# A change to a kernel

A Trainium2 kernel in raw Bass. Each change is traced through the code before it is run; then its result is given, and at the end why.

## The inputs

From the reference program:

~~~python
kernel_name = 'mk_dlrm_tower_d1_rec_r8_18cb6b'
~~~

The reference program's inputs, by name, type and shape:

~~~text
dense_ctx: float32 [2048, 16]
ids: int32 [2048, 32]
tbl_0: float32 [125000, 16]
tbl_1: float32 [12500, 16]
tbl_2: float32 [1000, 16]
tbl_3: float32 [1000, 16]
tbl_4: float32 [12500, 16]
tbl_5: float32 [1250, 16]
tbl_6: float32 [125000, 16]
tbl_7: float32 [12500, 16]
tbl_8: float32 [1000, 16]
tbl_9: float32 [1250, 16]
tbl_10: float32 [1250, 16]
tbl_11: float32 [1000, 16]
tbl_12: float32 [1250, 16]
tbl_13: float32 [1250, 16]
tbl_14: float32 [1250, 16]
tbl_15: float32 [125000, 16]
tbl_16: float32 [1000, 16]
tbl_17: float32 [125000, 16]
tbl_18: float32 [1250, 16]
tbl_19: float32 [12500, 16]
tbl_20: float32 [12500, 16]
tbl_21: float32 [1000, 16]
tbl_22: float32 [1000, 16]
tbl_23: float32 [12500, 16]
tbl_24: float32 [125000, 16]
tbl_25: float32 [12500, 16]
tbl_26: float32 [1250, 16]
tbl_27: float32 [1250, 16]
tbl_28: float32 [1000, 16]
tbl_29: float32 [125000, 16]
tbl_30: float32 [1000, 16]
tbl_31: float32 [12500, 16]
W_top1: float32 [208, 512]
b_top1: float32 [512]
W_top2: float32 [512, 256]
b_top2: float32 [256]
W_top3: float32 [256, 1]
L0_rec_W0: float32 [32, 32, 64]
L0_rec_W1: float32 [32, 64, 64]
L0_rec_W2: float32 [32, 64, 64]
~~~

## The kernel

This version passes the check below. Lines that stand in the diff are not repeated here, as marked.

~~~python
from contextlib import ExitStack
import concourse.bass as bass
import numpy as np
from concourse import mybir
FP32 = mybir.dt.float32
F32R = mybir.dt.float32r
I32 = mybir.dt.int32
U32 = mybir.dt.uint32
ACT = mybir.ActivationFunctionType
ALU = mybir.AluOpType
AX = mybir.AxisListType
B, M, D, K = 2048, 32, 16, 64
NB = 128
BT = B // NB
BLK = 512
PAIRS = B * D // (2 * BLK)
H1, H2 = 512, 256
# ... lines 18 to 36 stand in the diff
def within(x, low, high):
    return not is_int(x) or low <= x <= high
class Step:
    def __init__(self, c, k):
        self.c, self.k = c, k
        self.s = UNROLL * c + (STEP0 + k)
        self.b = 2 * c + (STEP0 + k) // 2
        self.odd = (STEP0 + k) % 2
        first = is_int(self.s) and self.s < 2
        per = PREP + MLP + 2 * SQUARES
        self.event = self.b * per + PREP + SQUARES + (self.odd * SQUARES) - (0 if first else MLP)
    def of_parity(self, d):
        return self.c + ((STEP0 + self.k) // 2 + d) // 2 + 1
    def pair_parity(self, d):
# ... lines 51 to 75 stand in the diff
    for s in range(STEP0):
        one_step(None, peeled(s))
    with eng.Fori(0, LOOPS) as c:
        for k in range(UNROLL):
# ... lines 80 to 90 stand in the diff
        def sb(name, shape, dt=FP32):
            return ctx.enter_context(nc.sbuf_tensor(name, shape, dt))
        def pb(name, shape):
            return ctx.enter_context(nc.psum_tensor(name, shape, FP32))
# ... lines 95 to 110 stand in the diff
        wt_b = sb("wt_b", [128, H1])
        wt_c = sb("wt_c", [ND + 1, H1])
# ... lines 113 to 120 stand in the diff
        x0 = [sb(f"x0_{i}", [128, D * NB], F32R) for i in range(2)]
# ... lines 122 to 136 stand in the diff
        s_ids = [sem(f"ids_loaded{i}") for i in range(2)]
        s_const = sem("consts_loaded")
        s_w0 = sem("w0_loaded")
        s_w12 = sem("w12_loaded")
        s_wtop = sem("wtop_loaded")
        s_gather = sem("gathered")
        s_go = sem("gather_may_start")
        s_sel = sem("selectors_ready")
        s_ones = sem("ones_ready")
        s_prep = sem("w0_steps")
        s_u = sem("u_ready")
        s_dtr = sem("dense_transposed")
        s_dt = sem("dense_t_ready")
        s_high = sem("high_ready")
        s_low = sem("low_ready")
        s_ev = sem("event_ready")
        s_taken = sem("event_taken")
# ... lines 154 to 165 stand in the diff
        def w0_pieces():
            for s in range(M // 2 + 1):
                t, p = s // 4, 32 * (s % 4)
                for lo, hi, wrap in ((0, M - s, 0), (M - s, M, M)):
                    if hi == lo:
                        continue
                    first = lo * M + lo + s - wrap
                    n = hi - lo
                    yield (w0_mh[p + lo:p + hi, t, :], w0_flat[first:first + (M + 1) * (n - 1) + 1:M + 1, :])
                    if 0 < s < M // 2:
                        first = (lo + s - wrap) * M + lo
                        yield (w0_hm[p + lo:p + hi, t, :],
                               w0_flat[first:first + (M + 1) * (n - 1) + 1:M + 1, :])
        W0_DMAS = len(list(w0_pieces())) + 2
        block = ctx.enter_context(nc.Block())
        @block.sync
        def _(sp):
            def load_ids(b, par):
                sp.dma_start(idx[par][:, :], ids[bass.ds(b * NB, NB), :]).then_inc(s_ids[par], 16)
            load_ids(0, 0)
            load_ids(1, 1)
            sp.dma_start(dense_in[:, :, 0:ND], dense.rearrange("(t p) f -> p t f", p=NB)).then_inc(s_const, 16)
            sp.dma_start(ident[:, :], identity).then_inc(s_const, 16)
            sp.dma_start(rows_raw[:, :, :], sel_rows).then_inc(s_const, 16)
            sp.dma_start(sums_raw[:, :, :], sel_sums).then_inc(s_const, 16)
            for l, w in ((1, w1), (2, w2)):
                for mi in range(2):
                    sp.dma_start(wk[l][64 * mi:64 * mi + 64, :, :],
                                 w.rearrange("(i two) h k -> two h i k", two=2)[mi]).then_inc(s_w12, 16)
            sp.dma_start(wt_a[:, :], w_top1[0:2 * K, :]).then_inc(s_wtop, 16)
            for h in range(2):
                sp.dma_start(wt_b[64 * h:64 * h + 64, :], w_top1[2 * K:3 * K, :]).then_inc(s_wtop, 16)
            sp.dma_start(wt_c[0:ND, :], w_top1[3 * K:3 * K + ND, :]).then_inc(s_wtop, 16)
            sp.dma_start(wt_c[ND:ND + 1, :], b_top1.rearrange("(a n) -> a n", a=1)).then_inc(s_wtop, 16)
            sp.dma_start(wt2[:, :, :], w_top2.rearrange("(k p) n -> p k n", p=128)).then_inc(s_wtop, 16)
            sp.dma_start(wt3[:, :], w_top3.rearrange("(k p) n -> p (k n)", p=128),
                         allow_slow_non_contiguous=True).then_inc(s_wtop, 16)
            sp.dma_start(bt2[:, :], b_top2.rearrange("(k p) -> p k", p=128),
                         allow_slow_non_contiguous=True).then_inc(s_wtop, 16)
            sp.wait_ge(s_gather, 16 * M)
            load_ids(2, 0)
            def tile_traffic(b, par, load):
                if load:
                    sp.wait_ge(s_gather, 16 * M * (b + 2))
                    load_ids(b + 3, 1 - par)
                sp.wait_ge(s_y, b + 1)
                sp.dma_start(out.rearrange("b one -> one b")[:, bass.ds(b * NB, NB)], y[:, bass.ds(b * NB, NB)])\
                    .then_inc(s_out, 16)
            with sp.Fori(0, BT - 4, 2) as b:
                tile_traffic(b, 0, True)
                tile_traffic(b + 1, 1, True)
            for b in range(BT - 4, BT):
                tile_traffic(b, b % 2, b + 3 < BT)
            sp.wait_ge(s_out, 16 * BT)
        @block.gpsimd
        def _(pool):
            def gather(b, par, nth, lo, hi):
                if lo == 0:
                    pool.wait_ge(s_ids[par], 16 * nth)
                    if not is_int(b) or b > 0:
                        pool.wait_ge(s_low, b)
                        pool.wait_ge(s_high, b)
                pool.sem_inc(s_go, 1)
                for m in range(lo, hi):
                    pool.indirect_dma_start(
                        emb[:, m, :], None, tables[m],
                        bass.IndirectOffsetOnAxis(ap=idx[par][:, m:m + 1].bitcast(U32), axis=0)
                    ).then_inc(s_gather, 16)
            def z_of_layer(l, pair, pp, tp, b):
                p = 64 * l
                a_half, b_half = xk[l][pp][0][0:p, :], xk[l][pp][1][0:p, :]
                pool.wait_ge(s_x[l], pair + 1)
# ... lines 238 to 257 stand in the diff
                pool.wait_ge(s_zr, 3 * b + 2)
                pool.tensor_tensor(zr12[0:64, :], zh[1][:, 0:NB], zh[1][:, NB:2 * NB], ALU.add).then_inc(s_zr, 1)
                pool.wait_ge(s_zr, 3 * b + 3)
            pool.memset(dense_in[:, :, ND:ND + 1], 1.0).then_inc(s_ones, 1)
            gather(0, 0, 1, 0, M)
            gather(1, 1, 1, 0, M // 2)
            z_of_layer(1, 0, 0, 0, 0)
            def one_step(c, st):
                s, b = st.s, st.b
                if st.odd:
                    if within(b, 1, BT):
                        z_reduce(b - 1, st.tile_parity(-2))
                    if within(b, 0, BT - 3):
                        gather(b + 2, st.tile_parity(), st.of_parity(2), 0, M // 2)
                else:
                    if within(b, 2, BT):
# ... lines 274 to 283 stand in the diff
        @block.scalar
        def _(act):
            for dst, src in w0_pieces():
                act.dma_start(dst, src).then_inc(s_w0, 16)
            act.dma_start(w0_rows[:, :, :], w0).then_inc(s_w0, 16)
            act.dma_start(w0_cols[:, :, :], w0.rearrange("m h k -> h m k")).then_inc(s_w0, 16)
            def split_high(b):
                act.wait_ge(s_gather, 16 * M * (b + 1))
                nc.scalar.copy(parts[:, :, :, 0, :],
                               emb[:, :, :].rearrange("p m d -> p d m").unsqueeze(2)
                               .to_broadcast([128, D, 2, M])).then_inc(s_high, 1)
            def prep_event(e, n, tp):
                act.wait_ge(s_ev, e + 1)
                nc.scalar.copy(x0[tp][:, n * BLK:(n + 1) * BLK], exch[:, :]).then_inc(s_taken, 1)
            def square_event(e, t, half, pair):
                p = 128 if t < SHIFT_TILES - 1 else 32
                if t >= 2:
                    act.wait_ge(s_l0, SHIFT_TILES * pair + t - 1)
                elif not is_int(pair) or pair > 0:
# ... lines 303 to 333 stand in the diff
                    nc.scalar.activation(h1[:, :, :], exch[:, :].rearrange("p (m b) -> p m b", b=NB),
                                         ACT.Relu).then_inc(s_taken, 1)
                elif n == 1:
                    for j in range(H2 // 128):
                        last = nc.scalar.activation(h2[:, j, :], exch[:, j * NB:(j + 1) * NB], ACT.Relu,
                                                    bias=bt2[:, j:j + 1])
                    last.then_inc(s_taken, 1)
                else:
                    nc.scalar.copy(y[:, bass.ds(b * NB, NB)], exch[0:1, 0:NB]).then_inc(s_taken, 1)
                    act.wait_ge(s_taken, e + 1)
                    act.sem_inc(s_y, 1)
            split_high(0)
            for n in range(PREP):
                prep_event(n, n, 0)
# ... lines 348 to 358 stand in the diff
                    if slot in SQ_SLOT and within(s, 0, PAIRS - 2):
# ... lines 360 to 379 stand in the diff
        @block.vector
        def _(dve):
            dve.wait_ge(s_const, 16 * 4)
            nc.vector.tensor_copy(rows[:, :, :], rows_raw[:, :, :]).then_inc(s_sel, 1)
            nc.vector.tensor_copy(sums[:, :, :], sums_raw[:, :, :]).then_inc(s_sel, 1)
            dve.wait_ge(s_w0, 16 * W0_DMAS)
            nc.vector.tensor_reduce(w0_sum[:, 0, :], w0_rows[:, :, :].rearrange("p h k -> p k h"), AX.X,
                                    ALU.add).then_inc(s_prep, 1)
            nc.vector.tensor_reduce(w0_sum[:, 1, :], w0_cols[:, :, :].rearrange("p h k -> p k h"), AX.X,
                                    ALU.add).then_inc(s_prep, 1)
            dve.wait_ge(s_prep, 2)
            nc.vector.tensor_tensor(w0_sum[:, 2, :], w0_sum[:, 0, :], w0_sum[:, 1, :], ALU.add).then_inc(s_prep, 1)
            dve.wait_ge(s_prep, 3)
            nc.vector.scalar_tensor_tensor(out=w0_hm[0:M, 0, :], in0=w0_mh[0:M, 0, :], scalar=3.0,
                                           in1=w0_sum[:, 2, :], op0=ALU.mult, op1=ALU.subtract).then_inc(s_prep, 1)
            dve.wait_ge(s_prep, 4)
            nc.vector.tensor_tensor(w0_pair[:, :, :], w0_mh[:, 0:4, :], w0_hm[:, :, :], ALU.add).then_inc(s_prep, 1)
            dve.wait_ge(s_prep, 5)
# ... lines 398 to 404 stand in the diff
                nc.vector.tensor_tensor(parts[:, :, :, 1, :],
                                        emb[:, :, :].rearrange("p m d -> p d m").unsqueeze(2)
# ... lines 407 to 433 stand in the diff
            mm = nc.tensor.matmul
            def exchange(e):
                if not (is_int(e) and e == 0):
                    pe.wait_ge(s_taken, e)
            def prep_event(e, n, tp, b):
                exchange(e)
                if n == 0:
                    pe.wait_ge(s_low, b + 1)
                for i in range(4):
                    last = nc.tensor.transpose(
                        exch[:, i * NB:(i + 1) * NB],
                        parts[:, 4 * n + i, :, :, :].rearrange("p a b m -> p (a b m)").bitcast(FP32), ident[:, :])
                last.then_inc(s_ev, 1)
            def square_event(e, t, half, pp, tp):
                exchange(e)
                c = pp * 2 * BLK + half * BLK
                mm(exch[:, :], sums[:, t, :], x0[tp][0:64, c:c + BLK], start=True, stop=True).then_inc(s_ev, 1)
            def l0_tile(e_b, t, pair):
                p = 128 if t < SHIFT_TILES - 1 else M
                pe.wait_ge(s_taken, e_b + 1)
                if t == 0 and not (is_int(pair) and pair == 0):
                    pe.wait_ge(s_x[1], pair)
                for half in range(2):
# ... lines 457 to 490 stand in the diff
                exchange(e)
                for j in range(H2 // 128):
                    for k in range(H1 // 128):
                        last = mm(exch[:, j * NB:(j + 1) * NB], wt2[:, k, j * 128:(j + 1) * 128], h1[:, k, :],
                                  start=k == 0, stop=k == H1 // 128 - 1)
                last.then_inc(s_ev, 1)
            def mlp3(e):
                exchange(e)
                for k in range(H2 // 128):
                    last = mm(exch[0:1, 0:NB], wt3[:, k:k + 1], h2[:, k, :], start=k == 0, stop=k == H2 // 128 - 1)
                last.then_inc(s_ev, 1)
            pe.wait_ge(s_const, 16 * 4)
            pe.wait_ge(s_ones, 1)
            for b in range(BT):
                last = nc.tensor.transpose(wide[0:ND + 1, b // 8, b // 4 % 2, (b % 4) * NB:(b % 4 + 1) * NB],
                                           dense_in[:, b, :], ident[:, :])
            last.then_inc(s_dtr, 1)
            for n in range(PREP):
                prep_event(n, n, 0, 0)
            pe.wait_ge(s_sel, 2)
            pe.wait_ge(s_u, 2)
            for t in range(SHIFT_TILES):
                for half in range(2):
                    square_event(PREP + 2 * t + half, t, half, 0, 0)
                if t:
                    l0_tile(PREP + 2 * t - 1, t - 1, 0)
# ... lines 517 to 541 stand in the diff
                    if slot in SQ_SLOT and within(s, 0, PAIRS - 2):
                        if first_square is None:
                            first_square = e
                        square_event(e, *SQ_SLOT[slot], st.pair_parity(1), st.tile_parity(1))
                        e = e + 1
                    if st.odd and within(b, 1, BT):
                        if slot in MLP1_SLOT:
                            mlp1(e, MLP1_SLOT[slot], b - 1)
                            if slot == max(MLP1_SLOT):
                                e = e + 1
                        if slot == MLP2_SLOT:
                            mlp2(e)
                            e = e + 1
                        if slot == MLP3_SLOT:
                            mlp3(e)
                            e = e + 1
# ... lines 558 to 571 stand in the diff
            mlp2(e + 1)
            mlp3(e + 2)
def kernel(**inputs):
    import numpy as _np
    import concourse.bacc as _bacc
    from concourse import mybir as _mybir
    from concourse.bass_utils import run_bass_kernel_spmd as _run
    nc = _bacc.Bacc("TRN2", target_bir_lowering=False, num_devices=1)
    arrays = {}
    def dram(name, a):
        a = _np.ascontiguousarray(a)
        arrays[f"in_{name}"] = a
        return nc.dram_tensor(f"in_{name}", a.shape, _mybir.dt.from_np(a.dtype), kind="ExternalInput").ap()
    args = {n: dram(n, inputs[n]) for n in inputs}
    p = _np.arange(128)[:, None, None]
    j = _np.arange(NT // 2)[None, :, None]
    q = _np.arange(128)[None, None, :]
    sel_rows = (p % M == 4 * j + 2 * (p // 64) + q // 64).astype(_np.float32)
    p, t = p[:64], _np.arange(SHIFT_TILES)[None, :, None]
    shift = 4 * t + q // M
    sel_sums = ((p % M == q % M) | (p % M == (q % M + shift) % M)).astype(_np.float32)
    out = nc.dram_tensor("out_0", (B, 1), FP32, kind="ExternalOutput").ap()
    tower(nc, args["dense_ctx"], args["ids"], [args[f"tbl_{f}"] for f in range(M)],
          args["W_top1"], args["b_top1"], args["W_top2"], args["b_top2"], args["W_top3"],
          args["L0_rec_W0"], args["L0_rec_W1"], args["L0_rec_W2"],
          dram("sel_rows", sel_rows), dram("sel_sums", sel_sums),
          dram("identity", _np.eye(128, dtype=_np.float32)), out)
    r = _run(nc, [arrays], core_ids=[0])
    return r.results[0]["out_0"]
~~~

## The check

Each version is built for the chip and then run in the instruction-level simulator with its race detector on. The run must end, and the outputs must be finite and agree with the reference within bounds. A version can fail by a data race, a semaphore race, a deadlock, NaN or inf, wrong values, a read of memory that it has not written, or a refusal by the build. The simulator fills memory that was never written with NaN and refuses most reads of bytes that still belong to an earlier tile. The race detector takes semaphore waits and drains, with what follows from them, as order. Queue order serves between TensorE's matmuls and transposes, except in the row-tile case below; on another engine it does not order a compute instruction's write after an earlier compute instruction's read, whatever the distance. It also counts as data races, when nothing orders them, two engines on one PSUM bank and 32-partition quadrant, reads included; two matmuls from different row tiles of one tiling mode into one bank and quadrant; and two Pool instructions in which different Q7 cores both read or both write the same 16 partitions, the cores being counted from each operand's start partition. A wait on an engine's compute instruction covers its earlier compute instructions. Most reads of SBUF or PSUM bytes last written under another tensor's name are refused, padding included.

## Change 1, to the kernel above

~~~diff
--- before.py
+++ after.py
@@ -18,19 +18,24 @@
 ND = 16
 SHIFT_TILES = 5
 NT = M * K // 128
-UNITS = NT
-PBUF = 8
+HALF = NT // 2
+DIRECT = 2
+KEPT = HALF - DIRECT
+RING = 8
 PREP = D * NB // BLK
 SQUARES = 2 * SHIFT_TILES
 MLP = 3
 STEP0, UNROLL, LOOPS = 3, 4, 6
 LAST = PAIRS
+ORDER = [(1, 0), (1, 1)] + [x for j in range(HALF - 2) for x in ((2, j), (1, j + 2))] + [(2, HALF - 2), (2, HALF - 1)]
+SLOTS = 2 * len(ORDER)
 PREP_SLOT = {1 + e: e for e in range(PREP)}
 SQ_SLOT = {5 + 2 * n: (n // 2, n % 2) for n in range(SQUARES)}
 L0_SLOT = {9 + 4 * t: t for t in range(SHIFT_TILES)}
 MLP1_SLOT = {24 + m: m for m in range(4)}
-MLP2_SLOT, MLP3_SLOT = 29, 31
-X3_SLOT, X2_SLOT, X1_SLOT = 2, 18, 26
+DENSE_SLOT, MLP2_SLOT, MLP3_SLOT = 20, 29, 31
+X3_SLOT, X2_SLOT, X1_SLOT = 2, 30, 26
+KEEP_LAG = 0
 SPLIT_HIGH_SLOT, SPLIT_LOW_SLOT = 22, 25
 def is_int(x):
     return isinstance(x, int)
@@ -51,25 +56,46 @@
         return (STEP0 + self.k + d) % 2
     def tile_parity(self, d=0):
         return ((STEP0 + self.k + d) // 2) % 2
-    def stage(self, layer):
-        s = self.s
-        if layer == 1:
-            if not within(s, 0, PAIRS - 1):
+    def at(self, d):
+        if is_int(self.s):
+            return peeled(self.s + d) if 0 <= self.s + d <= LAST else None
+        return Step(self.c, self.k + d)
+    def has(self, layer):
+        return within(self.s, 0, PAIRS - 1) if layer == 1 else within(self.s, 1, LAST)
+    def quad(self, pos):
+        d, pos = pos // len(ORDER), pos % len(ORDER)
+        step = self.at(d) if d else self
+        return Quad(step, pos) if step and step.has(ORDER[pos][0]) else None
+class Quad:
+    def __init__(self, step, pos):
+        self.step, self.pos = step, pos
+        self.layer, self.j = ORDER[pos]
+        d = 0 if self.layer == 1 else -1
+        self.pair, self.pp, self.tp = step.s + d, step.pair_parity(d), step.tile_parity(d)
+        self.kept = self.layer == 1 and self.j >= DIRECT
+        self.wide = self.layer == 1 or self.j < DIRECT
+        s = step.s
+        before = [ORDER[p] for p in range(pos) if step.has(ORDER[p][0])]
+        n_wide = sum(l == 1 or j < DIRECT for l, j in before)
+        first = is_int(s) and s == 0
+        self.index = (0 if first else 2 * HALF * s - HALF) + len(before)
+        self.wide_index = (0 if first else (HALF + DIRECT) * s - DIRECT) + n_wide
+        self.buf = n_wide % 2 if self.wide else 2
+        phase = (STEP0 + step.k + d) % UNROLL
+        self.slot = (KEPT * phase + self.j - DIRECT) % RING
+        self.kept_index = KEPT * self.pair + (self.j - DIRECT)
+    def earlier(self, wide, n=1):
+        p = self.pos
+        while n:
+            p -= 1
+            if p < -len(ORDER):
                 return None
-            base = 0 if is_int(s) and s == 0 else 2 * UNITS * s - UNITS
-            return Stage(1, s, self.pair_parity(0), self.tile_parity(0), base)
-        if not within(s, 1, LAST):
-            return None
-        base = 2 * UNITS * s - (UNITS if is_int(s) and s == LAST else 0)
-        return Stage(2, s - 1, self.pair_parity(-1), self.tile_parity(-1), base)
-class Stage:
-    def __init__(self, layer, pair, pair_parity, tile_parity, base):
-        self.layer, self.pair, self.base = layer, pair, base
-        self.pp, self.tp = pair_parity, tile_parity
-def quads(sg):
-    if is_int(sg.base):
-        return sg.base // 2
-    return UNITS * (sg.pair + 1) if sg.layer == 2 else UNITS * sg.pair - UNITS // 2
+            q = self.step.quad(p)
+            if q and q.wide == wide:
+                n -= 1
+        return q
+def units(n):
+    return 2 * n
 def peeled(s):
     return Step((s - STEP0) // UNROLL, (s - STEP0) % UNROLL)
 def run_steps(eng, one_step):
@@ -80,11 +106,6 @@
             one_step(c, Step(c, k))
     for s in range(STEP0 + UNROLL * LOOPS, LAST + 1):
         one_step(None, peeled(s))
-def neighbour(c, step, d):
-    if c is None:
-        s = step.s + d
-        return peeled(s) if 0 <= s <= LAST else None
-    return Step(c, step.k + d)
 def tower(nc, dense, ids, tables, w_top1, b_top1, w_top2, b_top2, w_top3, w0, w1, w2,
           sel_rows, sel_sums, identity, out):
     with ExitStack() as ctx:
@@ -95,16 +116,8 @@
         def sem(name):
             return ctx.enter_context(nc.semaphore(name))
         ident = sb("ident", [128, 128])
-        rows_raw = sb("rows_raw", [128, NT // 2, 128])
         rows = sb("rows", [128, NT // 2, 128], F32R)
-        sums_raw = sb("sums_raw", [64, SHIFT_TILES, 128])
         sums = sb("sums", [64, SHIFT_TILES, 128], F32R)
-        w0_mh = sb("w0_mh", [128, SHIFT_TILES, K])
-        w0_hm = sb("w0_hm", [128, 4, K])
-        w0_rows = sb("w0_rows", [M, M, K])
-        w0_cols = sb("w0_cols", [M, M, K])
-        w0_sum = sb("w0_sum", [M, 3, K])
-        w0_pair = sb("w0_pair", [128, 4, K])
         u = sb("u", [128, SHIFT_TILES, K])
         wk = {1: sb("w1s", [128, NT, K]), 2: sb("w2s", [128, NT, K])}
         wt_a = sb("wt_a", [128, H1])
@@ -113,8 +126,6 @@
         wt2 = sb("wt2", [128, H1 // 128, H2])
         wt3 = sb("wt3", [128, H2 // 128])
         bt2 = sb("bt2", [128, H2 // 128])
-        dense_in = sb("dense_in", [128, BT, ND + 1])
-        dense_t = sb("dense_t", [ND + 1, B])
         idx = [sb(f"idx{i}", [128, M], I32) for i in range(2)]
         emb = sb("emb", [128, M, D])
         parts = sb("parts", [128, D, 2, 2, M], F32R)
@@ -122,15 +133,32 @@
         sq = [[sb(f"sq{i}{h}", [128, BLK]) for h in "ab"] for i in range(2)]
         xk = {l: [[sb(f"x{l}_{i}{h}", [128, BLK]) for h in "ab"] for i in range(2)] for l in (1, 2)}
         x3 = [sb(f"x3_{i}", [128, BLK]) for i in range(2)]
-        prod = sb("prod", [128, PBUF, 2, BLK])
-        z = {l: [sb(f"z{l}_{i}", [64 * l, BLK]) for i in range(2)] for l in (1, 2)}
-        zt = {l: sb(f"zt{l}", [64 * l, BLK]) for l in (1, 2)}
-        z3 = sb("z3", [128, BLK])
-        zh = {l: sb(f"zh{l}", [64 if l == 1 else 128, 2 * NB]) for l in (1, 2, 3)}
+        prod = sb("prod", [128, 3, 2, 2, BLK])
+        kept = sb("kept", [128, RING, 2, 2, BLK])
+        mixed = sb("mixed", [128, B])
+        dense_t = mixed[64:64 + ND + 1, :]
+        y = mixed[96:97, :]
+        dense_now = sb("dense_now", [ND + 1, NB])
+        z2 = sb("z2", [128, 2, BLK])
+        z = {1: [mixed[0:64, i * BLK:(i + 1) * BLK] for i in range(2)], 2: [z2[:, i, :] for i in range(2)]}
+        zh23 = sb("zh23", [128, 2, 2 * NB])
+        zh = {1: mixed[0:64, 2 * BLK:2 * BLK + 2 * NB], 2: zh23[:, 0, :], 3: zh23[:, 1, :]}
         zr12, zr3 = sb("zr12", [128, NB]), sb("zr3", [128, NB])
         h1 = sb("h1", [128, H1 // 128, NB])
         h2 = sb("h2", [128, H2 // 128, NB])
-        y = sb("y", [1, B])
+        def stage(slot, p, shape):
+            n = int(np.prod(shape))
+            flat = kept[0:p, slot, :, :, :].rearrange("p h r n -> p (h r n)")[:, 0:n]
+            return flat if len(shape) == 1 else flat.rearrange("p (a b) -> p a b", b=shape[1])
+        rows_raw = stage(0, 128, (NT // 2, 128))
+        sums_raw = stage(1, 64, (SHIFT_TILES, 128))
+        w0_mh = stage(2, 128, (SHIFT_TILES, K))
+        w0_hm = stage(3, 128, (4, K))
+        w0_pair = stage(4, 128, (4, K))
+        w0_rows = stage(5, M, (M, K))
+        w0_cols = stage(6, M, (M, K))
+        dense_in = stage(7, 128, (BT, ND + 1))
+        w0_sum = sb("w0_sum", [M, 3, K])
         wide = pb("wide", [128, 2, 2, BLK])
         acc = [pb(f"acc{l}", [128, BLK]) for l in range(3)]
         exch = pb("exch", [128, BLK])
@@ -154,12 +182,14 @@
         s_l0 = sem("l0_tile_done")
         s_wide = sem("wide_ready")
         s_prod = sem("prod_ready")
+        s_keep = sem("rows_kept")
         s_quad = sem("quad_done")
         s_x = {1: sem("x1_ready"), 2: sem("x2_ready"), 3: sem("x3_ready")}
         s_zm = {1: sem("z1_second"), 2: sem("z2_second")}
         s_z = {1: sem("z1_summed"), 2: sem("z2_summed"), 3: sem("z3_summed")}
         s_half = sem("z_halved")
         s_zr = sem("z_reduced")
+        s_dense = sem("dense_now_ready")
         s_y = sem("y_ready")
         s_out = sem("out_stored")
         w0_flat = w0.rearrange("m h k -> (m h) k")
@@ -238,20 +268,20 @@
                 if pp == 0:
                     if not is_int(b) or b >= 2:
                         pool.wait_ge(s_half, 3 * (b - 1))
-                    pool.tensor_tensor(z[l][tp][:, :], a_half, b_half, ALU.add).then_inc(s_z[l], 1)
+                    pool.tensor_tensor(z[l][tp], a_half, b_half, ALU.add).then_inc(s_z[l], 1)
                 else:
-                    pool.tensor_tensor(zt[l][:, :], a_half, b_half, ALU.add).then_inc(s_zm[l], 1)
+                    pool.wait_ge(s_z[l], pair)
+                    pool.tensor_tensor(z[l][tp], z[l][tp], a_half, ALU.add).then_inc(s_zm[l], 1)
                     pool.wait_ge(s_zm[l], b + 1)
-                    pool.wait_ge(s_z[l], pair)
-                    pool.tensor_tensor(z[l][tp][:, :], z[l][tp][:, :], zt[l][:, :], ALU.add).then_inc(s_z[l], 1)
+                    pool.tensor_tensor(z[l][tp], z[l][tp], b_half, ALU.add).then_inc(s_z[l], 1)
             def z_reduce(b, tp):
                 pool.wait_ge(s_x[3], 2 * b + 2)
-                pool.tensor_tensor(z3[:, :], x3[0][:, :], x3[1][:, :], ALU.add).then_inc(s_z[3], 1)
+                pool.tensor_tensor(x3[0][:, :], x3[0][:, :], x3[1][:, :], ALU.add).then_inc(s_z[3], 1)
                 pool.wait_ge(s_z[1], 2 * b + 2)
                 pool.wait_ge(s_z[2], 2 * b + 2)
                 pool.wait_ge(s_z[3], b + 1)
-                for l, zl in ((1, z[1][tp]), (2, z[2][tp]), (3, z3)):
-                    pool.tensor_tensor(zh[l][:, :], zl[:, 0:2 * NB], zl[:, 2 * NB:4 * NB], ALU.add).then_inc(s_half, 1)
+                for l, zl in ((1, z[1][tp]), (2, z[2][tp]), (3, x3[0])):
+                    pool.tensor_tensor(zh[l], zl[:, 0:2 * NB], zl[:, 2 * NB:4 * NB], ALU.add).then_inc(s_half, 1)
                 pool.wait_ge(s_half, 3 * b + 3)
                 pool.tensor_tensor(zr12[:, :], zh[2][:, 0:NB], zh[2][:, NB:2 * NB], ALU.add).then_inc(s_zr, 1)
                 pool.tensor_tensor(zr3[:, :], zh[3][:, 0:NB], zh[3][:, NB:2 * NB], ALU.add).then_inc(s_zr, 1)
@@ -274,10 +304,10 @@
                         pool.wait_ge(s_y, b - 1)
                     if within(b, 0, BT - 2):
                         gather(b + 1, st.tile_parity(2), None, M // 2, M)
+                if within(s, 0, PAIRS - 2):
+                    z_of_layer(1, s + 1, st.pair_parity(1), st.tile_parity(1), b + st.odd)
                 if within(s, 0, PAIRS - 1):
                     z_of_layer(2, s, st.pair_parity(0), st.tile_parity(), b)
-                if within(s, 0, PAIRS - 2):
-                    z_of_layer(1, s + 1, st.pair_parity(1), st.tile_parity(1), b + st.odd)
             run_steps(pool, one_step)
             pool.wait_ge(s_y, BT - 1)
             z_reduce(BT - 1, (BT - 1) % 2)
@@ -303,31 +333,32 @@
                     act.wait_ge(s_l0, SHIFT_TILES * pair - t)
                 act.wait_ge(s_ev, e + 1)
                 nc.scalar.activation(sq[t % 2][half][0:p, :], exch[0:p, :], ACT.Square).then_inc(s_taken, 1)
-            def evacuate(layer, pair, pp, tile):
-                nxt = layer + 1
+            def evacuate(layer, st, d):
+                nxt, pair, pp = layer + 1, st.s + d, st.pair_parity(d)
                 if layer == 0:
                     act.wait_ge(s_l0, SHIFT_TILES * (pair + 1))
                 else:
-                    act.wait_ge(s_quad, stage_end(layer, pair) // 2 if is_int(pair)
-                                else stage_end(layer, pair, 2))
+                    last = (st if layer == 1 else st.at(-1)).quad(ORDER.index((layer, HALF - 1)))
+                    act.wait_ge(s_quad, last.index + 1)
                 if nxt == 3:
                     if pp == 0 and not (is_int(pair) and pair < 2):
-                        act.wait_ge(s_z[3], tile)
+                        act.wait_ge(s_half, 3 * (st.b - 1))
                     nc.scalar.activation(x3[pp][:, :], acc[2][:, :], ACT.Relu).then_inc(s_x[3], 1)
                     return
                 if not is_int(pair) or pair >= 2:
-                    act.wait_ge(s_prod, stage_end(nxt, pair - 2))
+                    user = st.at(-1).quad(ORDER.index((nxt, HALF - 1)))
+                    act.wait_ge(s_prod, units(user.index + 1))
                     act.wait_ge(s_z[nxt], pair - 1)
                 for half in range(2):
                     for copy in range(2):
                         last = nc.scalar.activation(xk[nxt][pp][half][64 * copy:64 * copy + 64, :],
                                                     acc[layer][64 * half:64 * half + 64, :], ACT.Relu)
                 last.then_inc(s_x[nxt], 1)
-            def stage_end(layer, pair, per=1):
-                n = UNITS // per
-                if layer == 1:
-                    return n if is_int(pair) and pair == 0 else 2 * n * pair
-                return 2 * n * (pair + 1) + (0 if is_int(pair) and pair == PAIRS - 1 else n)
+            def keep_rows(q, half):
+                act.wait_ge(s_prod, units(q.index) + half + 1)
+                nc.scalar.copy(kept[:, q.slot, half, :, :], wide[:, half, :, :]).then_inc(s_keep, 1)
+            def pick_dense(b):
+                nc.scalar.copy(dense_now[:, :], dense_t[:, bass.ds(b * NB, NB)]).then_inc(s_dense, 1)
             def mlp_event(e, n, b):
                 act.wait_ge(s_ev, e + 1)
                 if n == 0:
@@ -348,11 +379,11 @@
             for t in range(SHIFT_TILES):
                 for half in range(2):
                     square_event(PREP + 2 * t + half, t, half, 0)
-            evacuate(0, 0, 0, 0)
+            evacuate(0, peeled(0), 0)
             act.wait_ge(s_wtop, 16 * 8)
             def one_step(c, st):
                 s, b, e = st.s, st.b, st.event
-                for slot in range(2 * UNITS):
+                for slot in range(SLOTS):
                     if st.odd and slot in PREP_SLOT and within(b, 0, BT - 2):
                         prep_event(e, PREP_SLOT[slot], st.tile_parity(2))
                         e = e + 1
@@ -360,20 +391,27 @@
                         square_event(e, *SQ_SLOT[slot], s + 1)
                         e = e + 1
                     if st.odd and within(b, 1, BT):
+                        if slot == DENSE_SLOT:
+                            pick_dense(b - 1)
                         n = {max(MLP1_SLOT): 0, MLP2_SLOT: 1, MLP3_SLOT: 2}.get(slot)
                         if n is not None:
                             mlp_event(e, n, b - 1)
                             e = e + 1
                     if slot == X3_SLOT and within(s, 2, LAST):
-                        evacuate(2, s - 2, st.pair_parity(0), b - 1)
+                        evacuate(2, st, -2)
                     if slot == X2_SLOT and within(s, 0, PAIRS - 1):
-                        evacuate(1, s, st.pair_parity(0), b)
+                        evacuate(1, st, 0)
                     if slot == X1_SLOT and within(s, 0, PAIRS - 2):
-                        evacuate(0, s + 1, st.pair_parity(1), b + st.odd)
+                        evacuate(0, st, 1)
                     if slot == SPLIT_HIGH_SLOT and not st.odd and within(b, 0, BT - 2):
                         split_high(b + 1)
+                    done = st.quad((slot - KEEP_LAG) // 2)
+                    if done and done.kept:
+                        keep_rows(done, (slot - KEEP_LAG) % 2)
             run_steps(act, one_step)
-            evacuate(2, PAIRS - 1, 1, BT - 1)
+            act.wait_ge(s_quad, 2 * HALF * PAIRS)
+            nc.scalar.activation(x3[1][:, :], acc[2][:, :], ACT.Relu).then_inc(s_x[3], 1)
+            pick_dense(BT - 1)
             e = peeled(PAIRS - 1).event + MLP
             for n in range(MLP):
                 mlp_event(e + n, n, BT - 1)
@@ -398,7 +436,7 @@
             nc.vector.tensor_scalar(u[:, 0:4, :], w0_pair[:, :, :], 0.5, None, ALU.mult).then_inc(s_u, 1)
             nc.vector.tensor_scalar(u[0:M, 4, :], w0_mh[0:M, 4, :], 0.5, None, ALU.mult).then_inc(s_u, 1)
             dve.wait_ge(s_dtr, 1)
-            nc.vector.tensor_copy(dense_t[:, :], wide[0:ND + 1, :, :, :].rearrange("p a b c -> p (a b c)"))\
+            nc.vector.tensor_copy(dense_t, wide[0:ND + 1, :, :, :].rearrange("p a b c -> p (a b c)"))\
                 .then_inc(s_dt, 1)
             def split_low(b):
                 dve.wait_ge(s_high, b + 1)
@@ -407,27 +445,28 @@
                                         .to_broadcast([128, D, 2, M]),
                                         parts[:, :, :, 0, :].bitcast(FP32), ALU.subtract).then_inc(s_low, 1)
             split_low(0)
-            def products(sg, i):
-                g = sg.base + i
-                if i == 0:
-                    dve.wait_ge(s_x[sg.layer], sg.pair + 1)
-                if i % 2 == 0 and not (is_int(g) and g < PBUF):
-                    dve.wait_ge(s_quad, (g - PBUF) // 2 + 1 if is_int(g)
-                                else quads(sg) + (i - PBUF) // 2 + 1)
-                dve.wait_ge(s_wide, g + 1)
-                nc.vector.tensor_tensor(prod[:, i % PBUF, :, :], wide[:, i % 2, :, :],
-                                        xk[sg.layer][sg.pp][i % 2][:, :].unsqueeze(1)
+            def products(q, half):
+                if q.j == 0 and half == 0:
+                    dve.wait_ge(s_x[q.layer], q.pair + 1)
+                last = q.earlier(q.wide, 2 if q.wide else 1)
+                if half == 0 and last:
+                    dve.wait_ge(s_quad, last.index + 1)
+                if q.wide:
+                    dve.wait_ge(s_wide, units(q.wide_index) + half + 1)
+                    source = wide[:, half, :, :]
+                else:
+                    dve.wait_ge(s_keep, units(q.kept_index) + half + 1)
+                    source = kept[:, q.slot, half, :, :]
+                nc.vector.tensor_tensor(prod[:, q.buf, half, :, :], source,
+                                        xk[q.layer][q.pp][half][:, :].unsqueeze(1)
                                         .to_broadcast([128, 2, BLK]), ALU.mult).then_inc(s_prod, 1)
             def one_step(c, st):
-                one, two = st.stage(1), st.stage(2)
-                for i in range(UNITS if one else 0):
-                    products(one, i)
-                for i in range(UNITS if two else 0):
-                    if UNITS + i == SPLIT_LOW_SLOT and not st.odd and within(st.b, 0, BT - 2):
+                for slot in range(SLOTS):
+                    if slot == SPLIT_LOW_SLOT and not st.odd and within(st.b, 0, BT - 2):
                         split_low(st.b + 1)
-                    products(two, i)
-                if is_int(st.s) and st.s == 0:
-                    split_low(1)
+                    q = st.quad(slot // 2)
+                    if q:
+                        products(q, slot % 2)
             run_steps(dve, one_step)
         @block.tensor
         def _(pe):
@@ -457,34 +496,37 @@
                     last = mm(acc[0][64 * half:64 * half + 64, :], u[0:p, t, :], sq[t % 2][half][0:p, :],
                               start=t == 0, stop=t == SHIFT_TILES - 1)
                 last.then_inc(s_l0, 1)
-            def repeat_rows(sg, i):
-                j, g = i // 2, sg.base + i
-                if not (is_int(g) and g < 2):
-                    pe.wait_ge(s_prod, g - 1)
-                c = sg.pp * 2 * BLK + (i % 2) * BLK
+            def repeat_rows(q, half):
+                last = q.earlier(True)
+                if last and last.kept:
+                    pe.wait_ge(s_keep, units(last.kept_index) + half + 1)
+                elif last:
+                    pe.wait_ge(s_prod, units(last.index) + half + 1)
+                c = q.pp * 2 * BLK + half * BLK
                 for r in range(2):
-                    last = mm(wide[:, i % 2, r, :], rows[64 * r:64 * r + 64, j, :],
-                              x0[sg.tp][64 * r:64 * r + 64, c:c + BLK], start=True, stop=True)
-                last.then_inc(s_wide, 1)
-            def contract(sg, j, r):
-                tile = 2 * j + r
+                    mmi = mm(wide[:, half, r, :], rows[64 * r:64 * r + 64, q.j, :],
+                             x0[q.tp][64 * r:64 * r + 64, c:c + BLK], start=True, stop=True)
+                mmi.then_inc(s_wide, 1)
+            def contract(q, r):
+                tile = 2 * q.j + r
                 if r == 0:
-                    pe.wait_ge(s_prod, sg.base + 2 * j + 2)
-                if tile == 0 and not (is_int(sg.pair) and sg.pair == 0):
-                    pe.wait_ge(s_x[sg.layer + 1], sg.pair)
+                    pe.wait_ge(s_prod, units(q.index + 1))
+                if tile == 0 and not (is_int(q.pair) and q.pair == 0):
+                    pe.wait_ge(s_x[q.layer + 1], q.pair)
                 for half in range(2):
-                    last = mm(acc[sg.layer][64 * half:64 * half + 64, :], wk[sg.layer][:, tile, :],
-                              prod[:, (2 * j + half) % PBUF, r, :], start=tile == 0, stop=tile == NT - 1)
+                    last = mm(acc[q.layer][64 * half:64 * half + 64, :], wk[q.layer][:, tile, :],
+                              prod[:, q.buf, half, r, :], start=tile == 0, stop=tile == NT - 1)
                 if r == 1:
                     last.then_inc(s_quad, 1)
             def mlp1(e, m, b):
                 if m == 0:
                     exchange(e)
                     pe.wait_ge(s_zr, 3 * (b + 1))
+                    pe.wait_ge(s_dense, b + 1)
                 c = slice(m * 128, (m + 1) * 128)
                 mm(exch[:, c], wt_a[:, c], zr12[:, :], start=True, stop=False)
                 mm(exch[:, c], wt_b[:, c], zr3[:, :], start=False, stop=False)
-                last = mm(exch[:, c], wt_c[:, c], dense_t[:, bass.ds(b * NB, NB)], start=False, stop=True)
+                last = mm(exch[:, c], wt_c[:, c], dense_now[:, :], start=False, stop=True)
                 if m == H1 // 128 - 1:
                     last.then_inc(s_ev, 1)
             def mlp2(e):
@@ -517,25 +559,14 @@
             l0_tile(PREP + SQUARES - 1, SHIFT_TILES - 1, 0)
             pe.wait_ge(s_dt, 1)
             for i in range(2):
-                repeat_rows(peeled(0).stage(1), i)
+                repeat_rows(peeled(0).quad(0), i)
             pe.wait_ge(s_w12, 16 * 4)
             pe.wait_ge(s_wtop, 16 * 8)
             def one_step(c, st):
                 s, b, e = st.s, st.b, st.event
-                before, behind = neighbour(c, st, -1), neighbour(c, st, 1)
-                stages = [st.stage(1), st.stage(2)]
-                prev = before.stage(2) if before else None
-                nxt = behind and (behind.stage(1) or behind.stage(2))
                 first_square = None
-                for slot in range(2 * UNITS):
-                    sg, i = stages[slot // UNITS], slot % UNITS
-                    lead = prev if slot < UNITS else stages[0]
-                    if sg:
-                        follow = (stages[1] if slot < UNITS else None) or nxt
-                        if i + 2 < UNITS:
-                            repeat_rows(sg, i + 2)
-                        elif follow:
-                            repeat_rows(follow, i + 2 - UNITS)
+                for slot in range(SLOTS):
+                    ahead, behind = st.quad(slot // 2 + 1), st.quad(slot // 2 - 1)
                     if st.odd and slot in PREP_SLOT and within(b, 0, BT - 2):
                         prep_event(e, PREP_SLOT[slot], st.tile_parity(2), b + 1)
                         e = e + 1
@@ -558,14 +589,13 @@
                     if slot in L0_SLOT and within(s, 0, PAIRS - 2):
                         t = L0_SLOT[slot]
                         l0_tile(first_square + 2 * t + 1, t, s + 1)
-                    if i < 2:
-                        if lead:
-                            contract(lead, UNITS // 2 - 1, i % 2)
-                    elif sg:
-                        contract(sg, i // 2 - 1, i % 2)
+                    if behind:
+                        contract(behind, slot % 2)
+                    if ahead and ahead.wide:
+                        repeat_rows(ahead, slot % 2)
             run_steps(pe, one_step)
             for r in range(2):
-                contract(peeled(LAST).stage(2), UNITS // 2 - 1, r)
+                contract(peeled(LAST).quad(len(ORDER) - 1), r)
             e = peeled(PAIRS - 1).event + MLP
             for m in range(H1 // 128):
                 mlp1(e, m, BT - 1)
~~~

### Trace

1. Hunks in order.
 - Constants: `HALF` 8, `DIRECT` 2, `KEPT` 6, `RING` 8, a 16-quad `ORDER`, `X2_SLOT` 18→30, `DENSE_SLOT` 20.
 - `Stage` becomes `Quad`, with `index`, `wide_index`, `kept_index`, `slot` and `buf`.
 - Buffers: the staging tensors become views of `kept`. `dense_t`, `y`, `z[1]` and `zh[1]` become views of `mixed`. `prod` has 3 buffers. `dense_now`, `z2` and `zh23` are new; `zt` and `z3` go.
 - Semaphores `s_keep` and `s_dense` are added.
 - Pool: z sums in place, `x3[0]` summed in place, layer order swapped.
 - ACT: new waits in `evacuate`, plus `keep_rows` and `pick_dense`.
 - DVE: `products` by quad, `split_low` at slot 25.
 - PE: `repeat_rows`, `contract` and `mlp1` with new waits.

2. Counts. Step 0 has 8 quads, steps 1..31 have 16, step 32 has 8, total 512. The base `2*HALF*s - HALF` gives 8 at s=1 and 504 at s=32, where 8+31*16=504. The wide base is 10s-2: 8 at s=1 and 318 at s=32, where 8+310=318. The final ACT wait `2 * HALF * PAIRS` is 512, which agrees.

3. Do symbolic steps agree with peeled ones? `slot = (KEPT * phase + j - 2) % 8`, with phase = pair mod 4. Four pairs advance 24, which is 0 mod 8, so unrolling keeps the slot. `buf` is `n_wide % 2` within the step; every earlier step contributes 8 or 10 wides, both even, so parity carries over.

4. PE production. Before the loop PE repeats (1,0). At position P it does `contract(behind)` for P-1, then `repeat_rows(ahead)` for P+1 if wide. At step 31, position 15, `quad(16)` is layer 1 of step 32, hence None. Step 32 gets (2,0) at position 1 and (2,1) at position 3, the latter with (1,2) absent. Thus `s_wide` rises in `wide_index` order. Contracts run in index order, step 32's last after `run_steps`, so `s_quad` equals index+1.

5. Reuse of `wide`: could PE overwrite a half that ACT or DVE still reads? For (2,1) the earlier wide is (1,2), kept, so PE waits `s_keep` for that half. For (1,2) it is (2,0), so PE waits `s_prod`. ACT reads only after `act.wait_ge(s_prod, units(q.index) + half + 1)`, so DVE has left those two banks. DVE's next read of that half needs `s_wide`, which follows `s_keep`. ACT on one half and DVE on the other use different banks. No PSUM conflict arises.

6. Ring reuse. Pair s, j=4 has kept index 6s+2 and replaces 6(s-1), which is pair s-1, j=2, read by (2,2) at position 6. (1,4) is position 7, and its `keep_rows` waits for its own product, later on DVE. Similarly (1,5) at 9 replaces what (2,3) read at 8; (1,6) at 11 follows (2,4) at 10; (1,7) at 13 follows (2,5) at 12. For j=2 and 3 the old data is pair s-2, j=6 and 7, read in step s-1. All ordered, and the earlier write is covered through the same read.

7. `prod` reuse. A wide product waits on the wide two back: (1,0) of the next step waits on (1,6), buf 0; (1,1) waits on (1,7), buf 1. Step 32's (2,0) also finds (1,6), buf 0. Narrow products share buf 2 and wait on the preceding narrow. At positions 14 and 15 these are adjacent: product 15 waits for contract 14, done on PE in slots 30 and 31. Does PE block first? It also repeats (1,0), which waits only on `s_keep` of (1,7), ACT slots 26 and 27. No cycle.

8. Staging in `kept`. The first `keep_rows` is step 0, (1,2), slot 0, waiting `s_prod` ≥ 5. DVE increments it after every preparatory read and after `s_const`, `s_w0` and `s_dtr`; `s_dtr` covers PE's reads of `dense_in`, and PE had waited on `s_ones` for the memset. The largest view, `w0_rows`, is 2048 elements, exactly one slot. Reads stay under the name `kept`.

9. Evacuations. Layer 1 at slot 30 waits for (1,7), contracted at PE slots 28 and 29. Its x2 buffer held pair s-2, last multiplied by (2,7) in step s-1, which is `user`; `s_z[2] >= pair-1` covers Pool. For layer 0, `user` is (1,7) of step s-1, pair s-1, two before s+1. Layer 2 at slot 2 waits for the previous step's (2,7), contracted at slots 0 and 1. `contract` tile 0 waits on `s_x` before overwriting the accumulator. DVE reaches (2,0) needing `s_x[2]` ≥ s, produced in step s-1.

10. Does interleaving deadlock ACT and PE? In slot 7 PE issues the square, contracts, then repeats (2,1) half 1 waiting on ACT. ACT takes the square first and keeps afterwards. Its keep needs product (1,2), whose rows PE issued in slots 4 and 5. PE slot 24 waits for the square taken in ACT slot 23, ahead of that slot's keep. PE `mlp1` needs `s_dense`, raised at ACT slot 20, and `s_zr`, whose x3 input ACT gives at slot 2. Pool's swap follows the new slots 26 then 30. `split_low(1)` in step 0 needs `s_high` 2, given at ACT slot 22. It closes.

11. In-place Pool work. On the odd pair Pool waits `s_z >= pair`, adds a, waits `s_zm`, adds b. The Trainium skill says Pool program order does not join its cores; each dependent pair here has a wait. For `x3[0]`, ACT at s=4 waits `s_half` ≥ 3, the third being the zh read of `x3[0]` in `z_reduce(0)`. The last ordinary one, s=32, waits 45 = 3*15, covering `z_reduce(14)`. That also protects `x3[1]` in the final write.

12. `mixed` and `dense_now`. Partitions 0–63 hold z and zh in columns 0–1279, 64–80 `dense_t`, 96 `y`; all are disjoint. `pick_dense` first runs at step 3, after many `s_prod` waits that follow DVE's write of `dense_t`. Before overwriting `dense_now`, ACT has already waited `s_ev` from the previous `mlp1`. There are 15 picks in steps 3..31 plus one final, so `s_dense` reaches 16. `dense_now` starts at partition 0, matching `wt_c` as matmul operands.

13. Space per partition: new 104960 B against 94016 B removed. With the printed remaining tensors the total is about 192300 B, below the Trainium skill's roughly 208 KiB usable. PSUM stays at 4+3+1 banks.

14. Forecast: no fault was found. The riskiest new access is ACT's write into a ring slot that DVE's layer 2 product reads; it is closed by `act.wait_ge(s_prod, units(q.index) + half + 1)` together with `ORDER`. The version should pass.

Verdict before the run: it passes the check (chance of passing: 89 in 100).

### Result

The version passed the check.

## Why change 1 passed

A near version deadlocked:

~~~text
DeadlockException: Deadlock detected!
simulate(): machine quiescent with 46 timeline(s) still parked — deadlock:
  core 0 I-1179: parked on SemWait { wait: SyncWait { sync_type: semaphore, id: 116, ant_name: Some("event_ready"), wait_mode: sem_ge_imm, wait_value: Some(30), wait_reg: None }, receive_overhead_ns: 8 }
  core 0 I-2560: parked on SemWait { wait: SyncWait { sync_type: semaphore, id: 122, ant_name: Some("quad_done"), wait_mode: sem_ge_imm, wait_value: Some(11), wait_reg: None }, receive_overhead_ns: 11 }
[cut]
~~~

From that version to this one:

~~~diff
--- before.py
+++ after.py
@@ -36,5 +36,5 @@
 DENSE_SLOT, MLP2_SLOT, MLP3_SLOT = 20, 29, 31
 X3_SLOT, X2_SLOT, X1_SLOT = 2, 30, 26
-KEEP_LAG = 1
+KEEP_LAG = 0
 SPLIT_HIGH_SLOT, SPLIT_LOW_SLOT = 22, 25
 def is_int(x):
@@ -568,6 +568,4 @@
                 for slot in range(SLOTS):
                     ahead, behind = st.quad(slot // 2 + 1), st.quad(slot // 2 - 1)
-                    if ahead and ahead.wide:
-                        repeat_rows(ahead, slot % 2)
                     if st.odd and slot in PREP_SLOT and within(b, 0, BT - 2):
                         prep_event(e, PREP_SLOT[slot], st.tile_parity(2), b + 1)
@@ -594,4 +592,6 @@
                     if behind:
                         contract(behind, slot % 2)
+                    if ahead and ahead.wide:
+                        repeat_rows(ahead, slot % 2)
             run_steps(pe, one_step)
             for r in range(2):
~~~

The easiest place to break is the crossing of ACT and PE around the square in slot 7 of a step that has both layers. PE's `repeat_rows` for (2,1) must wait on `s_keep`, because the preceding wide quad (1,2) is kept. ACT takes that slot's square before `keep_rows`.

Here ACT keeps (1,2) half 0 in slot 6. In slot 7 PE issues the square and `contract(behind, slot % 2)` before `repeat_rows(ahead, slot % 2)` for half 1. ACT can take the square and then keep half 1.

With `KEEP_LAG = 1` and the repeat first, PE stops in slot 6 of step 1, needing half 0 kept. ACT would do that in slot 7, behind square event 29, which waits `s_ev` for 30; PE issues it in its own slot 7. DVE's product (2,1) waits for (2,0), index 10, hence `quad_done` 11, whose contract PE has not reached. Both values match the message; which parked instruction belongs to which engine is likely, since the output is cut.

By the printed order, each edit alone would still leave a cycle (not run): with the repeat first, PE needs half 1 kept before it issues slot 7's square; with the lag, PE needs half 0 kept in slot 6, while ACT keeps it in slot 7 behind that square. The rule is in the code: each queue issues its own lines in order, and a wait must not depend on a later line of its own queue.

On a chip. No chip run of this version is shown, and a pass in the simulator leaves that open.

The trace in hindsight. Step 10 decided it: "In slot 7 PE issues the square, contracts, then repeats (2,1) half 1" is the order the near version lacks, and it rests on ACT's keep of half 0 in slot 6. Recounting gives the same figures elsewhere: 512 quads, first keep at `s_prod` 5, 104960 B added and 94016 B removed, about 192300 B in all, and 16 increments of `s_dense`. The result settles, for the simulator, the ring reuse of step 6, the staging views of step 8 and the in-place Pool sums of step 11.

To carry over. When one engine's copy frees a buffer that another engine refills, and the two also exchange events in the same slots, line up both queues slot by slot and half by half, including the order inside a slot, in the first step where every stage is active.
